# A change to a kernel

A Trainium2 kernel in raw Bass. Each change is traced through the code before it is run; then its result is given, and at the end why.

## The inputs

The reference program's inputs, by name, type and shape:

~~~text
L0_attn_x: float32 [16, 512, 128]
L0_attn_Wq: float32 [128, 128]
L0_attn_bq: float32 [128]
L0_attn_Wk: float32 [128, 128]
L0_attn_bk: float32 [128]
L0_attn_Wv: float32 [128, 128]
L0_attn_bv: float32 [128]
L0_attn_Wo: float32 [128, 128]
L0_attn_bo: float32 [128]
L0_attn_R: float32 [8, 8]
L0_ffn_rms_w: float32 [128]
L0_ffn_gate_w: float32 [8, 128]
L0_ffn_W1: float32 [8, 128, 512]
L0_ffn_b1: float32 [8, 512]
L0_ffn_W2: float32 [8, 512, 128]
L0_ffn_b2: float32 [8, 128]
L1_attn_W_DQ: float32 [64, 8]
L1_attn_W_UQ: float32 [8, 64]
L1_attn_W_DKV: float32 [128, 8]
L1_attn_W_UKV: float32 [16, 128]
L1_attn_W_QR: float32 [64, 8]
L1_attn_W_KR: float32 [64, 8]
L1_attn_W_O: float32 [8, 8]
L1_attn_q_norm_w: float32 [8]
L1_attn_k_norm_w: float32 [8]
L1_ffn_centroids: float32 [8, 128]
L1_ffn_w1: float32 [8, 128, 512]
L1_ffn_b1: float32 [8, 512]
L1_ffn_w2: float32 [8, 512, 128]
L1_ffn_b2: float32 [8, 128]
L1_ffn_gamma: float32 [8, 128]
L1_ffn_beta: float32 [8, 128]
~~~

## The kernel

This version passes the check below. Parts that the changes do not touch are left out, as marked.

~~~python
from contextlib import ExitStack
import numpy as np
import concourse.bass as bass
from concourse import mybir
F32 = mybir.dt.float32
BF16 = mybir.dt.bfloat16
I32 = mybir.dt.int32
ALU = mybir.AluOpType
ACT = mybir.ActivationFunctionType
AX_X = mybir.AxisListType.X
P = 128
D = 128
SEQ = 512
BATCHES = 16
TPB = SEQ // P
TILES = BATCHES * TPB
HEADS = 16
HD = D // HEADS
PAIRS = HEADS // 2
QUADS = HEADS // 4
E = 8
F = 512
FC = F // P
SLOT_TILES = TILES + E
HEAD = 2
X_LOADS = 4
LOW = -1e30
PARTS = [(0, 0), (1, 0), (2, 0), (0, 1), (1, 1), (0, 2)]
K_STACK = len(PARTS) * HD
K_FULL = K_STACK + 3
ARENA = 17200
LN_EPS = 1e-5
RMS_EPS0 = 1e-6
RMS_EPS1 = 1.1920929e-07
FFN_EPS1 = 1e-5
def expert_of(eng, reg, table, tile):
    eng.reg_load(reg, table[0:1, bass.ds(tile, 1)])
    return eng.snap(reg, min_val=0, max_val=E - 1)
class Count:
    def __init__(self, handle, per, head=HEAD):
        self.handle, self.per, self.head = handle, per, head
    def at(self, k, c):
        return k * self.per + (self.per * self.head + c)
    def start(self, eng):
        eng.sem_inc(self.handle, self.per * self.head)
def steps(eng, items, depth, body, peel=0):
    begin = max(depth + depth % 2, peel)
    turns = (items - begin) // 2
    flags = lambda t: [0 <= t - s < items for s in range(depth + 1)]
    for t in range(begin):
        body(t, t % 2, t // 2, flags(t))
    if turns == 1:
        for u in range(2):
            body(begin + u, u, begin // 2, flags(begin + u))
    elif turns > 1:
        with eng.Fori(0, turns) as turn:
            for u in range(2):
                body(turn * 2 + (begin + u), u, turn + begin // 2, [True] * (depth + 1))
    for t in range(begin + 2 * turns, items + depth):
        body(t, t % 2, t // 2, flags(t))
def build(nc, x, Wq, bq, Wk, bk, Wv, bv, Wo, bo, R, rms_w, gate_w, W1, b1, W2, b2,
# ... lines 62 to 64 left out
    with ctx:
        def sb(name, shape, dt=F32):
            return ctx.enter_context(nc.sbuf_tensor(name, shape, dt))
        def sem(name):
            return ctx.enter_context(nc.semaphore(name))
        def count(name, per=1, head=HEAD):
            return Count(sem(name), per, head)
        bank = [ctx.enter_context(nc.psum_tensor(f"bank{i}", [P, 512], F32)) for i in range(8)]
        sorted_x = nc.dram_tensor("sorted_x", (SLOT_TILES * P, D), F32, kind="Internal").ap()
        sorted_y = nc.dram_tensor("sorted_y", (SLOT_TILES * P, D), F32, kind="Internal").ap()
        parts_d = [nc.dram_tensor(f"parts_d{u}", (P, 6, SEQ), BF16, kind="Internal").ap() for u in range(2)]
        mrow_d = [nc.dram_tensor(f"mrow_d{h}", (24, SEQ), BF16, kind="Internal").ap() for h in range(2)]
        X = sb("X", [P, TILES, D])
        W1s = sb("W1s", [P, E * F])
# ... lines 79 to 81 left out
        b2bc = sb("b2bc", [P, E * D])
# ... lines 83 to 108 left out
        PROJ = sb("PROJ", [P, 4 * P])
        nrm8 = sb("nrm8", [HD, 2])
        kwbc = sb("kwbc", [P, HD])
        MV = sb("MV", [P, TILES, 2])
        RS = sb("RS", [P, TILES])
        R2 = sb("R2", [P, TILES])
        tmp64 = sb("tmp64", [P, 4, TILES])
        LG = sb("LG", [P, TILES, E])
# ... lines 117 to 122 left out
        EID = sb("EID", [P, SLOT_TILES], I32)
        POS = sb("POS", [P, TILES], I32)
        SC = sb("SC", [P, TILES])
        xs = sb("xs", [P, 2, TPB * D])
# ... lines 127 to 134 left out
        def carve(n, dt=F32):
            a = at_[0]
            at_[0] += n
            assert at_[0] <= ARENA, at_[0]
            v = arena[:, a:a + n]
            return v if dt == F32 else v.bitcast(dt)
# ... lines 141 to 147 left out
        xin = [carve(P) for _ in range(2)]
        xinT = [carve(P) for _ in range(2)]
        hs = [carve(F) for _ in range(2)]
        hb = [carve(F) for _ in range(2)]
        ha = [carve(F) for _ in range(2)]
        ys = [carve(D) for _ in range(2)]
# ... lines 154 to 164 left out
        MX = carve(HEADS * TPB)
# ... lines 166 to 192 left out
        cD = [{n: count(f"{n}_l{l}") for n in ("d_T", "d_xT", "d_h", "d_hs", "d_hT", "d_hb", "d_ha", "d_y",
                                               "d_ys")} for l in range(2)]
        s_xin = [[count(f"slots_in_l{l}_{u}", 16) for u in range(2)] for l in range(2)]
        s_yout = [[count(f"slots_out_l{l}_{u}", 16) for u in range(2)] for l in range(2)]
# ... lines 197 to 222 left out
        }
        tiles_of = lambda k: bass.ds(k * TPB, TPB)
        v3 = lambda ap, n: ap.rearrange("p (t c) -> p t c", t=n)
        N_W = 16 * 25
        block = ctx.enter_context(nc.Block())
        @block.sync
        def _(sp):
            for c in counts_by_engine["sp"]:
                c.start(sp)
            small = [
                (wn[:, 0, :], Wq), (wn[:, 1, :], Wk), (wn[:, 2, :], Wv), (wn[:, 3, :], Wo),
                (vecs[:, 0:1], bq.unsqueeze(1)), (vecs[:, 1:2], bk.unsqueeze(1)), (vecs[:, 2:3], rms_w.unsqueeze(1)),
                (bvo[:, 0, :], bv.partition_broadcast(P)), (bvo[:, 1, :], bo.partition_broadcast(P)),
                (Rn[:, :], R), (gln[:, 0, :], gate_w), (gln[:, 1, :], centroids),
# ... lines 237 to 239 left out
                (wsm[0:64, 0, HD:2 * HD], W_QR), (wsm[0:64, 0, 2 * HD:3 * HD], W_KR), (wsm[0:HD, 4, 0:HD], W_O),
                (nrm8[:, 0:1], q_norm_w.unsqueeze(1)), (kwbc[:, :], k_norm_w.partition_broadcast(P)),
                (b1L[0][:, :], b1.rearrange("e (c f) -> (e c) f", c=FC)),
            ]
            assert 16 * len(small) == N_W
            xt = x.rearrange("b (t p) d -> p (b t) d", p=P)
            n_x = TILES // X_LOADS
            def load_x(i):
                sp.dma_start(X[:, i * n_x:(i + 1) * n_x, :], xt[:, i * n_x:(i + 1) * n_x, :]).then_inc(s_x[i], 16)
            load_x(0)
            for dst, src in small:
                sp.dma_start(dst, src).then_inc(s_w, 16)
            for i in range(1, X_LOADS):
                load_x(i)
            sp.wait_ge(s_cst, 1)
            zt = sorted_x.rearrange("(n p) d -> n p d", p=P)
            for n in range(SLOT_TILES // TPB):
                sp.dma_start(zt[n * TPB:(n + 1) * TPB].rearrange("t p d -> p t d"),
                             zeros512[:, :].rearrange("p (t d) -> p t d", t=TPB)).then_inc(s_zd, 16)
            for e in range(0, E, 2):
                sp.dma_start(W1s[:, e * F:(e + 2) * F].rearrange("p (e f) -> p e f", e=2),
                             W1[e:e + 2].rearrange("e d f -> d e f")).then_inc(s_wf0, 16)
                sp.dma_start(W2s[:, e * F:(e + 2) * F].rearrange("p (ec d) -> p ec d", ec=2 * FC),
                             W2[e:e + 2].rearrange("e (c p) d -> p (e c) d", p=P)).then_inc(s_wf0, 16)
            sp.dma_start(b2bc[:, :].rearrange("p (e d) -> p e d", e=E), b2.partition_broadcast(P)).then_inc(s_wf0, 16)
            def expert_io(l):
                for u in range(2):
                    sp.wait_ge(s_scat[l][u].handle, s_scat[l][u].at(BATCHES // 2 - 1, 64))
                def step(t, u, half, active):
                    if active[0]:
                        sp.wait_ge(cD[l]["d_T"].handle, cD[l]["d_T"].at(t - 2, 1))
                        sp.dma_start(xin[u], sorted_x[bass.ds(t * P, P), :]).then_inc(s_xin[l][u].handle, 16)
                    if active[4]:
                        w = u
                        sp.wait_ge(cD[l]["d_ys"].handle, cD[l]["d_ys"].at(t - 4, 1))
                        sp.dma_start(sorted_y[bass.ds((t - 4) * P, P), :], ys[w]).then_inc(s_yout[l][w].handle, 16)
                steps(sp, SLOT_TILES, 4, step)
            sp.wait_ge(cC["c_x"].handle, cC["c_x"].at(BATCHES - 1, 1))
            expert_io(0)
            sp.wait_ge(cD[0]["d_y"].handle, cD[0]["d_y"].at(SLOT_TILES - 1, 1))
            sp.wait_ge(cD[0]["d_ys"].handle, cD[0]["d_ys"].at(SLOT_TILES - 1, 1))
            for e in range(0, E, 2):
                sp.dma_start(W1s[:, e * F:(e + 2) * F].rearrange("p (e f) -> p e f", e=2),
                             w1[e:e + 2].rearrange("e d f -> d e f")).then_inc(s_wf1, 16)
                sp.dma_start(W2s[:, e * F:(e + 2) * F].rearrange("p (ec d) -> p ec d", ec=2 * FC),
                             w2[e:e + 2].rearrange("e (c p) d -> p (e c) d", p=P)).then_inc(s_wf1, 16)
            sp.dma_start(b2bc[:, :].rearrange("p (e d) -> p e d", e=E), fb2.partition_broadcast(P)).then_inc(s_wf1, 16)
            sp.dma_start(b1L[1][:, :], fb1.rearrange("e (c f) -> (e c) f", c=FC)).then_inc(s_wf1, 16)
            sp.wait_ge(s_one, 1)
            def attention_io(t, u, half, active):
                b, w = t - 1, (u + 1) % 2
                if active[0]:
                    sp.wait_ge(cF["f_p2"].handle, cF["f_p2"].at(t, 1))
                    sp.wait_ge(cF["f_p3"].handle, cF["f_p3"].at(t, 1))
                    for h in range(2):
                        sp.wait_ge(s_stack[u][h].handle, s_stack[u][h].at(half - 1, 384))
                    sp.dma_start(parts_d[u], parts[:, :, :]).then_inc(s_parts[u].handle, 16)
                    sp.wait_ge(s_parts[u].handle, s_parts[u].at(half, 16))
                def stack(h):
                    src = parts_d[u].rearrange("(pair par d) s t -> par s d pair t", par=2, d=HD)
                    for par in range(2):
                        for r, (pq, pk) in enumerate(PARTS):
                            rows = slice(64 * par + HD * r, 64 * par + HD * r + HD)
                            sp.dma_start(qst[u][rows, 4 * h:4 * h + 4, :], src[par][pq][:, 4 * h:4 * h + 4, :]) \
                                .then_inc(s_stack[u][h].handle, 16)
                            sp.dma_start(kst[u][rows, 4 * h:4 * h + 4, :], src[par][3 + pk][:, 4 * h:4 * h + 4, :]) \
                                .then_inc(s_stack[u][h].handle, 16)
                def mrows(k, w, h):
                    sp.wait_ge(cF["f_mTc"].handle, cF["f_mTc"].at(k, h + 1))
                    sp.wait_ge(s_mrl[h].handle, s_mrl[h].at(k - 1, 32))
                    sp.dma_start(mrow_d[h], mrowT[h][0:24, :]).then_inc(s_mrw[h].handle, 16)
                    sp.wait_ge(s_mrw[h].handle, s_mrw[h].at(k, 16))
                    src = mrow_d[h].rearrange("(s pair par) t -> par s pair t", pair=4, par=2)
                    for par in range(2):
                        rows = slice(64 * par + K_STACK, 64 * par + K_FULL)
                        sp.dma_start(qst[w][rows, 4 * h:4 * h + 4, :], src[par]).then_inc(s_mrl[h].handle, 16)
# ... lines 316 to 331 left out
            def store(t, u, half, active):
                sp.wait_ge(cG[1].handle, cG[1].at(t, 1))
                sp.dma_start(od[:, tiles_of(t), :], X[:, tiles_of(t), :]).then_inc(s_out, 16)
            steps(sp, BATCHES, 0, store)
            sp.wait_ge(s_out, 16 * BATCHES)
        @block.gpsimd
        def _(pool):
# ... lines 339 to 373 left out
            def scatter(l, k, u, half):
                pool.nop(nofuse=True)
                for t in range(TPB):
                    g.indirect_dma_start(sorted_x[:, :], bass.IndirectOffsetOnAxis(ap=idx[:, u, t:t + 1], axis=0),
                                         xr[:, u, t * D:(t + 1) * D], None).then_inc(s_scat[l][u].handle, 16)
            def scaled_rows(k, u):
                g.tensor_tensor(v3(xr[:, u, :], TPB), v3(xs[:, u, :], TPB),
                                R2[:, tiles_of(k)].unsqueeze(2).to_broadcast([P, TPB, D]), ALU.mult)
                return g.tensor_copy(idx[:, u, :], POS[:, tiles_of(k)])
            pool.wait_ge(s_route, 1)
            pool.wait_ge(s_zd, 16 * (SLOT_TILES // TPB))
            def layer0(t, u, half, active):
                pool.wait_ge(cC["c_xs"].handle, cC["c_xs"].at(t, 1))
                pool.wait_ge(s_scat[0][u].handle, s_scat[0][u].at(half - 1, 64))
                scaled_rows(t, u).then_inc(cC["c_xr"].handle, 1)
                pool.wait_ge(cC["c_xr"].handle, cC["c_xr"].at(t, 1))
                scatter(0, t, u, half)
            steps(pool, BATCHES, 0, layer0, 2)
            def gather(l):
                for u in range(2):
                    pool.wait_ge(s_yout[l][u].handle, s_yout[l][u].at(SLOT_TILES // 2 - 1, 16))
                    pool.wait_ge(s_scat[l][u].handle, s_scat[l][u].at(BATCHES // 2 - 1, 64))
                def step(t, u, half, active):
                    pool.wait_ge(cG[l].handle, cG[l].at(t - 2, 1))
                    pool.wait_ge(s_gat[l][u].handle, s_gat[l][u].at(half - 1, 64))
                    pool.nop(nofuse=True)
                    g.tensor_copy(idx[:, u, :], POS[:, tiles_of(t)]).then_inc(c_idx[l].handle, 1)
                    pool.wait_ge(c_idx[l].handle, c_idx[l].at(t, 1))
                    pool.nop(nofuse=True)
                    for j in range(TPB):
                        g.indirect_dma_start(yg[:, u, j * D:(j + 1) * D], None, sorted_y[:, :],
                                             bass.IndirectOffsetOnAxis(ap=idx[:, u, j:j + 1], axis=0)) \
                            .then_inc(s_gat[l][u].handle, 16)
# ... lines 407 to 416 left out
            def layer1(t, u, half, active):
# ... lines 418 to 424 left out
                if active[0]:
# ... lines 426 to 428 left out
                    g.tensor_tensor(X[:, tiles_of(t), :], X[:, tiles_of(t), :], v3(xs[:, u, :], TPB),
                                    ALU.add).then_inc(cF["f_xadd"].handle, 1)
                    pool.wait_ge(cF["f_xr"].handle, cF["f_xr"].at(t, 1))
                    scatter(1, t, u, half)
                    pool.wait_ge(cF["f_Ae"].handle, cF["f_Ae"].at(t, 5))
                    pool.wait_ge(cF["f_ms"].handle, cF["f_ms"].at(t - 1, 1))
                    qk = raw[:, :, 0:256]
                    g.tensor_tensor(v3(sq, TPB), qk, qk, ALU.mult).then_inc(cF["f_sq"].handle, 1)
                    pool.wait_ge(cF["f_kn0"].handle, cF["f_kn0"].at(t, 1))
                    k3 = kn.rearrange("p (n d) -> p n d", d=HD)
# ... lines 439 to 455 left out
        def _(dve):
# ... lines 457 to 460 left out
            def tt(out, a, b, op):
                return v.tensor_tensor(out, a, b, op)
# ... lines 463 to 482 left out
            v.tensor_copy(wrep[:, 7, :], bank[2][:, 0:P]).then_inc(s_set_dv, 1)
            rcol = bank[2][:, P:P + HD].unsqueeze(1).to_broadcast([P, HEADS, HD])
            b3 = lambda ap: ap.rearrange("p (h d) -> p h d", h=HEADS)
            tt(b3(Rblk[:, :]), rcol, b3(blk[:, :]), ALU.mult)
            v.tensor_scalar(vecs[:, 3:4], bank[2][:, 136:137], HD ** -0.5, None, ALU.mult)
# ... lines 488 to 494 left out
            def stats_of_batch(k):
                for t in range(TPB):
                    v.bn_stats(st6[:, t, :], X[:, k * TPB + t, :])
                dve.drain()
                for t in range(TPB):
                    v.bn_aggr(mv4[:, t, :], st6[:, t, :])
                dve.drain()
                return v.tensor_copy(MV[:, tiles_of(k), :], mv4[:, :, :])
            n_sqrt = [0]
            def rsqrt64(dst, src):
                dve.drain()
                v.tensor_copy(tmp64[:, 0, :], src).then_inc(s_stat, 1)
                n_sqrt[0] += 1
                dve.wait_ge(s_sq, n_sqrt[0])
                v.reciprocal(dst, tmp64[:, 1, :])
                dve.drain()
                tt(tmp64[:, 2, :], dst, dst, ALU.mult)
                dve.drain()
                tt(tmp64[:, 2, :], tmp64[:, 2, :], src, ALU.mult)
                dve.drain()
                v.tensor_scalar(tmp64[:, 2, :], tmp64[:, 2, :], -0.5, 1.5, ALU.mult, ALU.add)
                dve.drain()
                tt(dst, dst, tmp64[:, 2, :], ALU.mult)
                dve.drain()
            def norms(eps2):
                dve.drain()
                v.tensor_scalar(tmp64[:, 3, :], MV[:, :, 1], LN_EPS, None, ALU.add)
                rsqrt64(RS[:, :], tmp64[:, 3, :])
                tt(tmp64[:, 3, :], RS[:, :], RS[:, :], ALU.mult)
                dve.drain()
                tt(tmp64[:, 3, :], tmp64[:, 3, :], MV[:, :, 1], ALU.mult)
                dve.drain()
                v.tensor_scalar(tmp64[:, 3, :], tmp64[:, 3, :], eps2, None, ALU.add)
                rsqrt64(R2[:, :], tmp64[:, 3, :])
            def normalize(k, u):
                for t in range(TPB):
                    ins = v.tensor_scalar(xs[:, u, t * D:(t + 1) * D], X[:, k * TPB + t, :],
                                          MV[:, k * TPB + t, 0:1], RS[:, bass.ds(k * TPB + t, 1)],
                                          ALU.subtract, ALU.mult)
                return ins
            def logits(l):
                c = cB[l]
                def step(t, u, half, active):
                    if active[0]:
                        dve.wait_ge(c["b_T"].handle, c["b_T"].at(t - 2, 1))
                        normalize(t, u).then_inc(c["b_xs"].handle, 1)
                    if active[1]:
                        w = (u + 1) % 2
                        dve.wait_ge(c["b_lg"].handle, c["b_lg"].at(t - 1, 1))
                        v.tensor_copy(LG[:, tiles_of(t - 1), :],
                                      v3(bank[2 + w][:, 0:TPB * E], TPB)).then_inc(c["b_lgc"].handle, 1)
                steps(dve, BATCHES, 1, step)
            n_pe = [0]
            def route(l):
                dve.drain()
                if l == 0:
                    tt(LG[:, :, :], LG[:, :, :], R2[:, :].unsqueeze(2).to_broadcast([P, TILES, E]), ALU.mult)
                    dve.drain()
                m = tmp64[:, 0, :]
                v.tensor_reduce(m, LG[:, :, :], AX_X, ALU.max)
                dve.drain()
                bc = lambda a: a.unsqueeze(2).to_broadcast([P, TILES, E])
                t3 = lambda i: rt[:, i, :].rearrange("p (t e) -> p t e", e=E)
                tt(t3(0), LG[:, :, :], bc(m), ALU.is_ge)
                dve.drain()
                tt(t3(0), t3(0), iotaE[:, :].unsqueeze(1).to_broadcast([P, TILES, E]), ALU.mult)
                dve.drain()
                v.tensor_reduce(tmp64[:, 1, :], t3(0), AX_X, ALU.max)
                if l == 0:
                    tt(t3(1), LG[:, :, :], bc(m), ALU.subtract)
                    dve.drain()
                    v.tensor_copy(t3(2), t3(1)).then_inc(s_rt_dv, 1)
# ... lines 567 to 573 left out
                if l == 0:
                    v.tensor_reduce(tmp64[:, 3, :], t3(2), AX_X, ALU.add)
                else:
                    v.tensor_scalar(tmp64[:, 3, :], tmp64[:, 2, :], 1.0, None, ALU.add)
                dve.drain()
                v.reciprocal(SC[:, :], tmp64[:, 3, :])
                dve.wait_ge(s_rt_pe, l + 1)
                cnt, rank = bank[0][:, :], bank[1][:, :]
                cum = rt[:, 1, :]
                v.tensor_tensor_scan(cum, ones512[:, :], cnt, 0.0, ALU.mult, ALU.add)
                dve.drain()
                cum3 = cum.rearrange("p (e t) -> p e t", e=E)
# ... lines 586 to 623 left out
            for i in range(X_LOADS):
                dve.wait_ge(s_x[i], 16)
                first = i * (BATCHES // X_LOADS)
                steps(dve, BATCHES // X_LOADS, 0, lambda t, u, half, active, first=first: stats_of_batch(t + first))
            norms(RMS_EPS0)
            logits(0)
            route(0)
            dve.wait_ge(s_wf0, 16 * 9)
            v.tensor_scalar(W1s[:, :], W1s[:, :], vecs[:, 2:3], None, ALU.mult)
            def attention0(t, u, half, active):
                c = cC
# ... lines 635 to 639 left out
                if active[1]:
                    dve.wait_ge(c["c_qkv"].handle, c["c_qkv"].at(t - 1, 1))
                    dve.wait_ge(c["c_kv"].handle, c["c_kv"].at(t - 3 + 0, 1))
                    tt(v3(v_s[w], TPB), v3(bank[3][:, :], TPB),
                       bvo[:, 0, :].unsqueeze(1).to_broadcast([P, TPB, D]), ALU.add).then_inc(c["c_v"].handle, 1)
                if active[2]:
                    k = t - 2
                    dve.wait_ge(c["c_exp"].handle, c["c_exp"].at(k, 1))
                    q3 = qp.rearrange("p (n d) -> p n d", d=HD)
                    v.tensor_reduce(qs, q3, AX_X, ALU.add)
                    dve.drain()
                    v.tensor_scalar(qs, qs, 1e-8, None, ALU.add)
                    dve.drain()
                    v.reciprocal(qr, qs)
                    dve.drain()
                    dve.wait_ge(c["c_qzT"].handle, c["c_qzT"].at(k - 1, 1))
                    tt(qz.rearrange("p (n d) -> p n d", d=HD), q3,
                       qr.unsqueeze(2).to_broadcast([P, TPB * HEADS, HD]), ALU.mult).then_inc(c["c_qz"].handle, 1)
                    dve.wait_ge(c["c_kv"].handle, c["c_kv"].at(k, 1))
                    tt(kvm, bank[7][:, 0:P], blk[:, :], ALU.mult).then_inc(c["c_kvm"].handle, 1)
                    dve.wait_ge(c["c_qzT"].handle, c["c_qzT"].at(k, 1))
                    v.tensor_copy(qzT, bank[6][:, :]).then_inc(c["c_qzTc"].handle, 1)
                    dve.wait_ge(c["c_kvo"].handle, c["c_kvo"].at(k, 1))
                    v.tensor_copy(kvo, bank[7][:, P:2 * P]).then_inc(c["c_kvoc"].handle, 1)
                    dve.wait_ge(c["c_o"].handle, c["c_o"].at(k, 1))
                    tt(v3(ot, TPB), v3(bank[0][:, :], TPB),
                       bvo[:, 1, :].unsqueeze(1).to_broadcast([P, TPB, D]), ALU.add)
                    dve.drain()
                    tt(X[:, tiles_of(k), :], X[:, tiles_of(k), :], v3(ot, TPB), ALU.add) \
                        .then_inc(c["c_x"].handle, 1)
            steps(dve, BATCHES, 2, attention0)
            def experts(l):
                c = cD[l]
                def step(t, u, half, active):
                    if active[1]:
                        k, w = t - 1, (u + 1) % 2
                        e = expert_of(dve, dve_e, EID, k)
                        dve.wait_ge(c["d_hT"].handle, c["d_hT"].at(k, 1))
                        dve.wait_ge(c["d_ha"].handle, c["d_ha"].at(k - 2, 1))
                        tt(v3(hb[w], FC), v3(bank[3 + w][:, :], FC),
                           b1T[:, bass.ds(e * FC, FC)].unsqueeze(2).to_broadcast([P, FC, P]), ALU.add) \
                            .then_inc(c["d_hb"].handle, 1)
                    if active[3]:
                        k, w = t - 3, (u + 1) % 2
                        dve.wait_ge(c["d_y"].handle, c["d_y"].at(k, 1))
                        dve.wait_ge(s_yout[l][w].handle, s_yout[l][w].at(half + u - 3, 16))
                        e = expert_of(dve, dve_e, EID, k)
                        tt(ys[w], bank[5 + w][:, 0:D], b2bc[:, bass.ds(e * D, D)], ALU.add) \
                            .then_inc(c["d_ys"].handle, 1)
                steps(dve, SLOT_TILES, 3, step)
            def combine(l, with_stats):
                def step(t, u, half, active):
                    dve.wait_ge(s_gat[l][u].handle, s_gat[l][u].at(half, 64))
                    if l == 1:
                        dve.wait_ge(cF["f_fin"].handle, cF["f_fin"].at(t, 1))
                    for j in range(TPB):
                        ins = v.scalar_tensor_tensor(out=X[:, t * TPB + j, :], in0=yg[:, u, j * D:(j + 1) * D],
                                                     scalar=SC[:, bass.ds(t * TPB + j, 1)], op0=ALU.mult,
                                                     in1=X[:, t * TPB + j, :], op1=ALU.add)
                    ins.then_inc(cG[l].handle, 1)
                    if with_stats:
                        dve.drain()
                        stats_of_batch(t)
                steps(dve, BATCHES, 0, step)
            experts(0)
            combine(0, True)
            norms(FFN_EPS1)
            logits(1)
            route(1)
            dve.wait_ge(s_wf1, 16 * 10)
            dve.wait_ge(s_set_pe, 4)
            v.tensor_copy(rt[:, 0, 0:E * FC], bank[1][:, 0:E * FC])
            dve.drain()
            tt(b1T[:, :], rt[:, 0, 0:E * FC], bank[2][:, 0:E * FC], ALU.add)
            for e in range(E):
                ins = v.tensor_scalar(W1s[:, e * F:(e + 1) * F], W1s[:, e * F:(e + 1) * F],
                                      gbT[:, e:e + 1], None, ALU.mult)
            ins.then_inc(s_f1, 1)
            s_items = [(h, qt) for h in range(HEADS) for qt in range(TPB)]
            def attention1(t, u, half, active):
# ... lines 720 to 722 left out
                def at(name, i, n):
                    dve.wait_ge(c[name].handle, c[name].at(i, n))
                def maximum(n):
                    h, qt = s_items[n]
                    width = (qt + 1) * P
                    at("f_S", b, n + 1)
                    at("f_mx", b, n - 1)
                    dve.nop(nofuse=True)
                    v.tensor_tensor_reduce(out=junk[:, n % 2, 0:width], in0=bank[n % 2][:, 0:width],
                                           in1=maskS[:, SEQ - width:], scale=1.0, scalar=3 * LOW,
                                           op0=ALU.add, op1=ALU.max, accum_out=MX[:, qt * HEADS + h:qt * HEADS + h + 1]) \
                        .then_inc(c["f_mx"].handle, 1)
                def max_parts(h):
# ... lines 736 to 747 left out
                    dve.drain()
                    tt(mp[:, :, 2, :], r[1], mp[:, :, 1, :], ALU.subtract).then_inc(c["f_mp"].handle, 1)
                def prepare(n):
                    if n == 0:
# ... lines 752 to 754 left out
                    if n == 20:
                        at("f_sq", a, 1)
                        v.tensor_reduce(ms, sq.rearrange("p (n d) -> p n d", d=HD), AX_X, ALU.add)
                        dve.drain()
                        v.tensor_scalar(ms, ms, 1.0 / HD, RMS_EPS1, ALU.mult, ALU.add).then_inc(c["f_ms"].handle, 1)
                    if n == 26:
                        at("f_ln", a, 1)
# ... lines 762 to 776 left out
                    if n in (40, 46):
# ... lines 778 to 781 left out
                        if i == 0:
                            v.scalar_tensor_tensor(out=r1[:, 0, :], in0=src, scalar=vecs[:, 3:4], op0=ALU.mult,
                                                   in1=parts[:, 0, :], op1=ALU.subtract).then_inc(c["f_r1"].handle, 1)
                        else:
                            tt(r1[:, 1, :], src, parts[:, 3, :], ALU.subtract).then_inc(c["f_r1"].handle, 1)
                def normalized_output(qd):
                    at("f_OT", k, qd + 1)
                    o4 = bank[7][:, :].rearrange("p (t j r) -> p t j r", t=TPB, r=32)
                    v.reciprocal(rden.rearrange("p (t j) -> p t j", t=TPB), o4[:, :, :, HD])
                    dve.drain()
                    if qd == 0:
                        at("f_fin", k - 1, 1)
                    tt(att.rearrange("p (t g j d) -> p t g j d", t=TPB, g=QUADS, d=HD)[:, :, qd],
                       o4[:, :, :, 0:HD], rden.rearrange("p (t j) -> p t j", t=TPB).unsqueeze(3)
                       .to_broadcast([P, TPB, 4, HD]), ALU.mult).then_inc(c["f_att"].handle, 1)
                for n in range(64):
                    if active[0]:
# ... lines 799 to 807 left out
                if active[2]:
                    normalized_output(3)
            steps(dve, BATCHES, 2, attention1)
            experts(1)
            combine(1, False)
        @block.scalar
        def _(act):
# ... lines 815 to 817 left out
            def root(n):
                act.wait_ge(s_stat, n)
                s.activation(tmp64[:, 1, :], tmp64[:, 0, :], ACT.Sqrt).then_inc(s_sq, 1)
            def transposed(l):
                c = cB[l]
                def step(t, u, half, active):
                    act.wait_ge(c["b_T"].handle, c["b_T"].at(t, 1))
                    act.wait_ge(c["b_lg"].handle, c["b_lg"].at(t - 2, 1))
                    s.copy(xT[:, u, :], bank[u][:, :]).then_inc(c["b_xT"].handle, 1)
                steps(act, BATCHES, 0, step)
            root(1)
            root(2)
# ... lines 830 to 832 left out
            def attention0(t, u, half, active):
                c = cC
                if active[0]:
                    act.wait_ge(c["c_T"].handle, c["c_T"].at(t, 1))
                    act.wait_ge(c["c_qkv"].handle, c["c_qkv"].at(t - 1, 1))
                    s.copy(xT[:, 0, :], bank[0][:, :]).then_inc(c["c_xT"].handle, 1)
                    act.wait_ge(c["c_qkv"].handle, c["c_qkv"].at(t, 1))
                    act.wait_ge(c["c_proj"].handle, c["c_proj"].at(t - 1, 1))
                    s.activation(qT, bank[1][:, :], ACT.Identity, bias=vecs[:, 0:1])
                    s.activation(qsq, bank[1][:, :], ACT.Square, bias=vecs[:, 0:1])
                    s.activation(kT, bank[2][:, :], ACT.Identity, bias=vecs[:, 1:2])
                    s.activation(ksq, bank[2][:, :], ACT.Square, bias=vecs[:, 1:2]).then_inc(c["c_qk"].handle, 1)
                if active[1]:
                    k = t - 1
                    act.wait_ge(c["c_proj"].handle, c["c_proj"].at(k, 1))
                    act.wait_ge(c["c_kv"].handle, c["c_kv"].at(k - 1, 1))
                    act.wait_ge(c["c_qz"].handle, c["c_qz"].at(k - 1, 1))
                    s.activation(kp, bank[5][:, :], ACT.Exp)
                    s.activation(qp, bank[4][:, :], ACT.Exp).then_inc(c["c_exp"].handle, 1)
            steps(act, BATCHES, 1, attention0)
            def experts(l, func):
                c = cD[l]
                def step(t, u, half, active):
                    if active[0]:
                        act.wait_ge(c["d_T"].handle, c["d_T"].at(t, 1))
                        act.wait_ge(c["d_h"].handle, c["d_h"].at(t - 2, 1))
                        s.copy(xinT[u], bank[0][:, u * P:u * P + P]).then_inc(c["d_xT"].handle, 1)
                        act.wait_ge(c["d_h"].handle, c["d_h"].at(t, 1))
                        act.wait_ge(c["d_hT"].handle, c["d_hT"].at(t - 2, 1))
                        s.copy(hs[u], bank[1 + u][:, :]).then_inc(c["d_hs"].handle, 1)
                    if active[1]:
                        k, w = t - 1, (u + 1) % 2
                        act.wait_ge(c["d_hb"].handle, c["d_hb"].at(k, 1))
                        act.wait_ge(c["d_y"].handle, c["d_y"].at(k - 2, 1))
                        s.activation(ha[w], hb[w], func).then_inc(c["d_ha"].handle, 1)
                steps(act, SLOT_TILES, 1, step)
            experts(0, ACT.Silu)
            root(3)
            root(4)
            transposed(1)
            act.wait_ge(s_rt_dv, 3)
            s.activation(tmp64[:, 2, :], tmp64[:, 2, :], ACT.Exp, scale=-1.0).then_inc(s_rt_ac, 1)
            act.wait_ge(s_route, 2)
            def attention1(t, u, half, active):
                c = cF
                a, b, k = t, t - 1, t - 2
                w = (u + 1) % 2
                def at(name, i, n):
                    act.wait_ge(c[name].handle, c[name].at(i, n))
                def prepare(n):
                    if n == 1:
                        at("f_A", a, 1)
                        at("f_A", a - 1, 5)
                        s.copy(xT[:, 0, :], bank[6][:, :]).then_inc(c["f_Ae"].handle, 1)
                    if n in (4, 7, 10, 13):
                        j = (n - 4) // 3
                        at("f_A", a, j + 2)
                        if j == 0:
                            at("f_kn", a - 1, 1)
                            at("f_qn", a - 1, 1)
                            at("f_va", a - 1, 1)
                        s.copy(raw[:, j, :], bank[6][:, 0:384])
                        s.copy(vst[:, j, :], bank[6][:, 384:512]).then_inc(c["f_Ae"].handle, 1)
                    if n == 23:
                        at("f_ms", a, 1)
# ... lines 898 to 900 left out
                    if n in (39, 45):
# ... lines 902 to 907 left out
                        else:
                            s.copy(parts[:, 3, :], bank[6][:, :]).then_inc(cF["f_p1"].handle, 1)
                    if n == 50:
                        at("f_r1", a, 2)
                        s.copy(parts[:, 1, :], r1[:, 0, :])
                        s.copy(parts[:, 4, :], r1[:, 1, :]).then_inc(c["f_p2"].handle, 1)
                def max_rows(h):
                    at("f_mT", b, h + 1)
                    act.wait_ge(s_mrw[h].handle, s_mrw[h].at(b - 1, 16))
                    s.copy(mrowT[h][0:24, :], bank[7][:, 0:256].bitcast(BF16)[0:24, :]) \
                        .then_inc(c["f_mTc"].handle, 1)
# ... lines 919 to 935 left out
            def evacuate_output(act, at, k, qd):
                at("f_PV", k, 16 * qd + 16)
                at("f_OT", k, qd)
                s.copy(OTs, bank[4 + qd % 2][:, :]).then_inc(cF["f_O"].handle, 1)
            steps(act, BATCHES, 2, attention1)
            experts(1, ACT.Relu)
        @block.tensor
        def _(pe):
# ... lines 944 to 946 left out
            pe_e = [pe.alloc_register(f"pe_expert{i}") for i in range(2)]
            def product(out, lhsT, rhs, start=True, stop=True, skip=False):
                return mm(out, lhsT, rhs, start=start, stop=stop, skip_group_check=skip)
            def transpose(out, in_, n=P):
                return nc.tensor.transpose(out, in_, ident[0:n, 0:n])
# ... lines 952 to 964 left out
            product(bank[2][:, P:P + HD], wsm[0:HD, 1, :], Rn[:, :])
            product(bank[2][:, 136:137], wsm[0:HD, 1, :], nrm8[:, 0:1]).then_inc(s_set_pe, 1)
            pe.wait_ge(s_set_dv, 3)
            product(bank[3][:, P:2 * P], wrep[:, 2, :], wrep[:, 3, :])
            product(bank[3][:, 2 * P:3 * P], wrep[0:64, 5, :], wrep[0:64, 4, :])
            product(bank[3][:, 3 * P:4 * P], wrep[:, 2, :], wrep[:, 7, :])
            product(bank[3][:, 0:P], wrep[0:64, 0, :], wrep[0:64, 1, :]).then_inc(s_set_pe, 1)
            def logits(l):
                c = cB[l]
                def step(t, u, half, active):
                    if active[0]:
                        pe.wait_ge(c["b_xs"].handle, c["b_xs"].at(t, 1))
                        pe.wait_ge(c["b_xT"].handle, c["b_xT"].at(t - 2, 1))
                        for j in range(TPB):
                            ins = transpose(bank[u][:, j * P:(j + 1) * P], xs[:, u, j * D:(j + 1) * D])
                        ins.then_inc(c["b_T"].handle, 1)
                    if active[1]:
                        k, w = t - 1, (u + 1) % 2
                        pe.wait_ge(c["b_xT"].handle, c["b_xT"].at(k, 1))
                        pe.wait_ge(c["b_lgc"].handle, c["b_lgc"].at(k - 2, 1))
                        for j in range(TPB):
                            ins = product(bank[2 + w][:, j * E:(j + 1) * E], xT[:, w, j * P:(j + 1) * P], glT[:, l, :])
                        ins.then_inc(c["b_lg"].handle, 1)
                steps(pe, BATCHES, 1, step)
            def route(l):
                pe.wait_ge(s_rt_dv, 2 * l + 2)
                oh = ohE[:, :, :].rearrange("p e t -> p (e t)")
                product(bank[0][:, :], onesb[:, :], oh)
                product(bank[1][:, :], tri[:, :], oh).then_inc(s_rt_pe, 1)
            pe.wait_ge(s_set_dv, 4)
            logits(0)
            route(0)
            pe.wait_ge(s_route, 1)
            def attention0(t, u, half, active):
                c = cC
                if active[0]:
# ... lines 1001 to 1007 left out
                    pe.wait_ge(c["c_v"].handle, c["c_v"].at(t - 1, 1))
                    product(bank[1][:, :], wT[:, 0, :], xT[:, 0, :])
                    product(bank[2][:, :], wT[:, 1, :], xT[:, 0, :])
                    for j in range(TPB):
                        ins = product(bank[3][:, j * P:(j + 1) * P], xT[:, 0, j * P:(j + 1) * P], wT[:, 2, :])
                    ins.then_inc(c["c_qkv"].handle, 1)
                if active[1]:
# ... lines 1015 to 1017 left out
                    for bk_, a, b in ((4, qT, qsq), (5, kT, ksq)):
                        for j in range(TPB):
                            cols = slice(j * P, (j + 1) * P)
                            product(bank[bk_][:, cols], a[:, cols], Rblk[:, :], stop=False)
                            ins = product(bank[bk_][:, cols], b[:, cols], sqblk[:, :], start=False)
                    ins.then_inc(c["c_proj"].handle, 1)
                if active[2]:
# ... lines 1025 to 1028 left out
                    for j in range(TPB):
                        cols = slice(j * P, (j + 1) * P)
                        ins = product(bank[7][:, 0:P], v_s[w][:, cols], kp[:, cols], start=(j == 0), stop=(j == TPB - 1))
                    ins.then_inc(c["c_kv"].handle, 1)
                    pe.wait_ge(c["c_qz"].handle, c["c_qz"].at(k, 1))
                    pe.wait_ge(c["c_qzTc"].handle, c["c_qzTc"].at(k - 1, 1))
                    for j in range(TPB):
                        ins = transpose(bank[6][:, j * P:(j + 1) * P], qz[:, j * P:(j + 1) * P])
                    ins.then_inc(c["c_qzT"].handle, 1)
                    pe.wait_ge(c["c_kvm"].handle, c["c_kvm"].at(k, 1))
                    product(bank[7][:, P:2 * P], kvm, wT[:, 3, :]).then_inc(c["c_kvo"].handle, 1)
                    pe.wait_ge(c["c_kvoc"].handle, c["c_kvoc"].at(k, 1))
                    pe.wait_ge(c["c_qzTc"].handle, c["c_qzTc"].at(k, 1))
                    if active[0]:
                        pe.wait_ge(c["c_xT"].handle, c["c_xT"].at(t, 1))
                    for j in range(TPB):
                        ins = product(bank[0][:, j * P:(j + 1) * P], qzT[:, j * P:(j + 1) * P], kvo)
                    ins.then_inc(c["c_o"].handle, 1)
            steps(pe, BATCHES, 2, attention0)
            def experts(l):
                c = cD[l]
                def step(t, u, half, active):
                    w = (u + 1) % 2
                    if active[0]:
                        pe.wait_ge(s_xin[l][u].handle, s_xin[l][u].at(half, 16))
                        pe.wait_ge(c["d_xT"].handle, c["d_xT"].at(t - 2, 1))
                        transpose(bank[0][:, u * P:u * P + P], xin[u]).then_inc(c["d_T"].handle, 1)
                    if active[3]:
                        k = t - 3
                        e = expert_of(pe, pe_e[1], EID, k)
                        pe.wait_ge(c["d_ha"].handle, c["d_ha"].at(k, 1))
                        pe.wait_ge(c["d_ys"].handle, c["d_ys"].at(k - 2, 1))
                        for j in range(FC):
                            ins = product(bank[5 + w][:, 0:D], ha[w][:, j * P:(j + 1) * P],
                                          W2s[:, bass.ds(e * (FC * D) + j * D, D)], start=(j == 0), stop=(j == FC - 1))
                        ins.then_inc(c["d_y"].handle, 1)
                    if active[0]:
                        e = expert_of(pe, pe_e[0], EID, t)
                        pe.wait_ge(c["d_xT"].handle, c["d_xT"].at(t, 1))
                        pe.wait_ge(c["d_hs"].handle, c["d_hs"].at(t - 2, 1))
                        product(bank[1 + u][:, :], xinT[u], W1s[:, bass.ds(e * F, F)]).then_inc(c["d_h"].handle, 1)
                    if active[1]:
                        k = t - 1
                        pe.wait_ge(c["d_hs"].handle, c["d_hs"].at(k, 1))
                        pe.wait_ge(c["d_hb"].handle, c["d_hb"].at(k - 2, 1))
                        for j in range(FC):
                            ins = transpose(bank[3 + w][:, j * P:(j + 1) * P], hs[w][:, j * P:(j + 1) * P])
                        ins.then_inc(c["d_hT"].handle, 1)
                steps(pe, SLOT_TILES, 3, step)
            pe.wait_ge(cC["c_x"].handle, cC["c_x"].at(BATCHES - 1, 1))
            experts(0)
            logits(1)
            route(1)
            pe.wait_ge(s_route, 2)
            pe.wait_ge(s_wf1, 16 * 10)
            transpose(bank[1][:, 0:E * FC], b1L[1][:, :], E * FC)
            for e in range(E):
                for j in range(FC):
                    ins = product(bank[2][:, e * FC + j:e * FC + j + 1], W1s[:, e * F + j * P:e * F + (j + 1) * P],
                                  gbT[:, E + e:E + e + 1])
            ins.then_inc(s_set_pe, 1)
            pe.wait_ge(s_f1, 1)
            s_items = [(h, qt) for h in range(HEADS) for qt in range(TPB)]
            def attention1(t, u, half, active):
                c = cF
                a, b, k = t, t - 1, t - 2
                w = (u + 1) % 2
                def at(name, i, n):
                    pe.wait_ge(c[name].handle, c[name].at(i, n))
                def prepare(n):
                    if n == 0:
                        at("f_xs", a, 1)
                        at("f_r1", a - 1, 2)
                        for j in range(TPB):
                            ins = transpose(bank[6][:, j * P:(j + 1) * P], xs[:, u, j * D:(j + 1) * D])
                        ins.then_inc(c["f_A"].handle, 1)
                    if n in (3, 6, 9, 12):
                        j = n // 3 - 1
                        at("f_Ae", a, j + 1)
                        product(bank[6][:, :], xT[:, 0, j * P:(j + 1) * P], PROJ[:, :]).then_inc(c["f_A"].handle, 1)
                    if n in (38, 44):
                        if n == 38:
# ... lines 1111 to 1120 left out
                def score(n):
                    h, qt = s_items[n]
                    r = slice(64 * (h % 2), 64 * (h % 2) + K_STACK)
                    if n in (0, 32):
                        pe.wait_ge(s_stack[w][n // 32].handle, s_stack[w][n // 32].at(half + u - 1, 384))
                    at("f_mx", b, n - 1)
                    product(bank[n % 2][:, 0:(qt + 1) * P], qst[w][r, h // 2, qt * P:(qt + 1) * P],
                            kst[w][r, h // 2, 0:(qt + 1) * P]).then_inc(c["f_S"].handle, 1)
                def score_T(n):
                    pair, kt, par = n // 8, (n % 8) // 2, n % 2
                    r = slice(64 * par, 64 * par + K_FULL)
                    if n in (0, 32):
                        pe.wait_ge(s_mrl[n // 32].handle, s_mrl[n // 32].at(k, 32))
                    at("f_P", k, n - 1)
                    wide = SEQ - kt * P
                    product(bank[2 + par][:, 0:wide], kst[u][r, pair, kt * P:(kt + 1) * P],
                            qst[u][r, pair, kt * P:SEQ], stop=False)
                    product(bank[2 + par][:, 0:P], identb[:, :], maskT[:, :], start=False).then_inc(c["f_ST"].handle, 1)
                def values(n):
                    pair, kt, par = n // 8, (n % 8) // 2, n % 2
# ... lines 1141 to 1153 left out
                def output_T(qd):
                    at("f_O", k, qd + 1)
                    at("f_att", k, qd)
                    if qd == 0:
                        at("f_mTc", k, 2)
                    elif active[1]:
                        at("f_mTc", b, 1)
                    for j in range(TPB):
                        ins = transpose(bank[7][:, j * P:(j + 1) * P], OTs[:, j * P:(j + 1) * P])
                    ins.then_inc(c["f_OT"].handle, 1)
                def max_rows(h):
                    at("f_mp", b, h + 1)
                    at("f_mTc", b - 1 + h, 2 - h)
                    if active[2]:
                        at("f_att", k, 1 if h == 0 else 4)
                    mp = mparts[:, 96 * h:96 * h + 96].rearrange("p (q s) -> p q s", q=TPB)
                    pb = bank[7][:, 0:256].bitcast(BF16)
                    for q in range(TPB):
                        ins = nc.tensor.transpose(pb[0:24, q * P:(q + 1) * P], mp[:, q, :], identb[:, :])
                    ins.then_inc(c["f_mT"].handle, 1)
# ... lines 1174 to 1195 left out
_INS = ['L0_attn_x', 'L0_attn_Wq', 'L0_attn_bq', 'L0_attn_Wk', 'L0_attn_bk', 'L0_attn_Wv', 'L0_attn_bv', 'L0_attn_Wo',
# ... lines 1197 to 1200 left out
def kernel(**inputs):
# ... lines 1202 to 1206 left out
    for name in _INS:
        a = np.ascontiguousarray(inputs[name])
        arrays[f"in_{name}"] = a
        args.append(nc.dram_tensor(f"in_{name}", a.shape, mybir.dt.from_np(a.dtype), kind="ExternalInput").ap())
    args.append(nc.dram_tensor("out_x", (BATCHES, SEQ, D), F32, kind="ExternalOutput").ap())
# ... lines 1212 to 1215 left out
~~~

## The check

Each version is built for the chip and then run in the instruction-level simulator with its race detector on. The run must end, and the outputs must be finite and agree with the reference within bounds. A version can fail by a data race, a semaphore race, a deadlock, NaN or inf, wrong values, a read of memory that it has not written, or a refusal by the build. The simulator fills memory that was never written with NaN and refuses most reads of bytes that still belong to an earlier tile.

## Change 1, to the kernel above

~~~diff
--- before.py
+++ after.py
@@ -269,11 +269,11 @@
                     if active[0]:
                         sp.wait_ge(cD[l]["d_T"].handle, cD[l]["d_T"].at(t - 2, 1))
                         sp.dma_start(xin[u], sorted_x[bass.ds(t * P, P), :]).then_inc(s_xin[l][u].handle, 16)
-                    if active[4]:
-                        w = u
-                        sp.wait_ge(cD[l]["d_ys"].handle, cD[l]["d_ys"].at(t - 4, 1))
-                        sp.dma_start(sorted_y[bass.ds((t - 4) * P, P), :], ys[w]).then_inc(s_yout[l][w].handle, 16)
-                steps(sp, SLOT_TILES, 4, step)
+                    if active[5]:
+                        w = (u + 1) % 2
+                        sp.wait_ge(cD[l]["d_ys"].handle, cD[l]["d_ys"].at(t - 5, 1))
+                        sp.dma_start(sorted_y[bass.ds((t - 5) * P, P), :], ys[w]).then_inc(s_yout[l][w].handle, 16)
+                steps(sp, SLOT_TILES, 5, step)
             sp.wait_ge(cC["c_x"].handle, cC["c_x"].at(BATCHES - 1, 1))
             expert_io(0)
             sp.wait_ge(cD[0]["d_y"].handle, cD[0]["d_y"].at(SLOT_TILES - 1, 1))
@@ -527,11 +527,10 @@
                 v.tensor_scalar(tmp64[:, 3, :], tmp64[:, 3, :], eps2, None, ALU.add)
                 rsqrt64(R2[:, :], tmp64[:, 3, :])
             def normalize(k, u):
-                for t in range(TPB):
-                    ins = v.tensor_scalar(xs[:, u, t * D:(t + 1) * D], X[:, k * TPB + t, :],
-                                          MV[:, k * TPB + t, 0:1], RS[:, bass.ds(k * TPB + t, 1)],
-                                          ALU.subtract, ALU.mult)
-                return ins
+                over = lambda a: a.to_broadcast([P, TPB, D])
+                tt(v3(xs[:, u, :], TPB), X[:, tiles_of(k), :], over(MV[:, tiles_of(k), 0:1]), ALU.subtract)
+                dve.drain()
+                return tt(v3(xs[:, u, :], TPB), v3(xs[:, u, :], TPB), over(RS[:, tiles_of(k)].unsqueeze(2)), ALU.mult)
             def logits(l):
                 c = cB[l]
                 def step(t, u, half, active):
@@ -671,22 +670,22 @@
             def experts(l):
                 c = cD[l]
                 def step(t, u, half, active):
-                    if active[1]:
-                        k, w = t - 1, (u + 1) % 2
+                    if active[2]:
+                        k = t - 2
                         e = expert_of(dve, dve_e, EID, k)
                         dve.wait_ge(c["d_hT"].handle, c["d_hT"].at(k, 1))
                         dve.wait_ge(c["d_ha"].handle, c["d_ha"].at(k - 2, 1))
-                        tt(v3(hb[w], FC), v3(bank[3 + w][:, :], FC),
+                        tt(v3(hb[u], FC), v3(bank[3 + u][:, :], FC),
                            b1T[:, bass.ds(e * FC, FC)].unsqueeze(2).to_broadcast([P, FC, P]), ALU.add) \
                             .then_inc(c["d_hb"].handle, 1)
-                    if active[3]:
-                        k, w = t - 3, (u + 1) % 2
+                    if active[4]:
+                        k = t - 4
+                        e = expert_of(dve, dve_e, EID, k)
                         dve.wait_ge(c["d_y"].handle, c["d_y"].at(k, 1))
-                        dve.wait_ge(s_yout[l][w].handle, s_yout[l][w].at(half + u - 3, 16))
-                        e = expert_of(dve, dve_e, EID, k)
-                        tt(ys[w], bank[5 + w][:, 0:D], b2bc[:, bass.ds(e * D, D)], ALU.add) \
+                        dve.wait_ge(s_yout[l][u].handle, s_yout[l][u].at(half - 3, 16))
+                        tt(ys[u], bank[5 + u][:, 0:D], b2bc[:, bass.ds(e * D, D)], ALU.add) \
                             .then_inc(c["d_ys"].handle, 1)
-                steps(dve, SLOT_TILES, 3, step)
+                steps(dve, SLOT_TILES, 4, step)
             def combine(l, with_stats):
                 def step(t, u, half, active):
                     dve.wait_ge(s_gat[l][u].handle, s_gat[l][u].at(half, 64))
@@ -853,19 +852,21 @@
             def experts(l, func):
                 c = cD[l]
                 def step(t, u, half, active):
+                    w = (u + 1) % 2
                     if active[0]:
                         act.wait_ge(c["d_T"].handle, c["d_T"].at(t, 1))
                         act.wait_ge(c["d_h"].handle, c["d_h"].at(t - 2, 1))
                         s.copy(xinT[u], bank[0][:, u * P:u * P + P]).then_inc(c["d_xT"].handle, 1)
-                        act.wait_ge(c["d_h"].handle, c["d_h"].at(t, 1))
-                        act.wait_ge(c["d_hT"].handle, c["d_hT"].at(t - 2, 1))
-                        s.copy(hs[u], bank[1 + u][:, :]).then_inc(c["d_hs"].handle, 1)
                     if active[1]:
-                        k, w = t - 1, (u + 1) % 2
+                        act.wait_ge(c["d_h"].handle, c["d_h"].at(t - 1, 1))
+                        act.wait_ge(c["d_hT"].handle, c["d_hT"].at(t - 3, 1))
+                        s.copy(hs[w], bank[1 + w][:, :]).then_inc(c["d_hs"].handle, 1)
+                    if active[2]:
+                        k = t - 2
                         act.wait_ge(c["d_hb"].handle, c["d_hb"].at(k, 1))
                         act.wait_ge(c["d_y"].handle, c["d_y"].at(k - 2, 1))
-                        s.activation(ha[w], hb[w], func).then_inc(c["d_ha"].handle, 1)
-                steps(act, SLOT_TILES, 1, step)
+                        s.activation(ha[u], hb[u], func).then_inc(c["d_ha"].handle, 1)
+                steps(act, SLOT_TILES, 2, step)
             experts(0, ACT.Silu)
             root(3)
             root(4)
@@ -1053,28 +1054,29 @@
                         pe.wait_ge(s_xin[l][u].handle, s_xin[l][u].at(half, 16))
                         pe.wait_ge(c["d_xT"].handle, c["d_xT"].at(t - 2, 1))
                         transpose(bank[0][:, u * P:u * P + P], xin[u]).then_inc(c["d_T"].handle, 1)
-                    if active[3]:
-                        k = t - 3
+                    if active[4]:
+                        k = t - 4
                         e = expert_of(pe, pe_e[1], EID, k)
                         pe.wait_ge(c["d_ha"].handle, c["d_ha"].at(k, 1))
                         pe.wait_ge(c["d_ys"].handle, c["d_ys"].at(k - 2, 1))
                         for j in range(FC):
-                            ins = product(bank[5 + w][:, 0:D], ha[w][:, j * P:(j + 1) * P],
+                            ins = product(bank[5 + u][:, 0:D], ha[u][:, j * P:(j + 1) * P],
                                           W2s[:, bass.ds(e * (FC * D) + j * D, D)], start=(j == 0), stop=(j == FC - 1))
                         ins.then_inc(c["d_y"].handle, 1)
-                    if active[0]:
-                        e = expert_of(pe, pe_e[0], EID, t)
-                        pe.wait_ge(c["d_xT"].handle, c["d_xT"].at(t, 1))
-                        pe.wait_ge(c["d_hs"].handle, c["d_hs"].at(t - 2, 1))
-                        product(bank[1 + u][:, :], xinT[u], W1s[:, bass.ds(e * F, F)]).then_inc(c["d_h"].handle, 1)
                     if active[1]:
                         k = t - 1
+                        e = expert_of(pe, pe_e[0], EID, k)
+                        pe.wait_ge(c["d_xT"].handle, c["d_xT"].at(k, 1))
+                        pe.wait_ge(c["d_hs"].handle, c["d_hs"].at(k - 2, 1))
+                        product(bank[1 + w][:, :], xinT[w], W1s[:, bass.ds(e * F, F)]).then_inc(c["d_h"].handle, 1)
+                    if active[2]:
+                        k = t - 2
                         pe.wait_ge(c["d_hs"].handle, c["d_hs"].at(k, 1))
                         pe.wait_ge(c["d_hb"].handle, c["d_hb"].at(k - 2, 1))
                         for j in range(FC):
-                            ins = transpose(bank[3 + w][:, j * P:(j + 1) * P], hs[w][:, j * P:(j + 1) * P])
+                            ins = transpose(bank[3 + u][:, j * P:(j + 1) * P], hs[u][:, j * P:(j + 1) * P])
                         ins.then_inc(c["d_hT"].handle, 1)
-                steps(pe, SLOT_TILES, 3, step)
+                steps(pe, SLOT_TILES, 4, step)
             pe.wait_ge(cC["c_x"].handle, cC["c_x"].at(BATCHES - 1, 1))
             experts(0)
             logits(1)
~~~

### Trace

1. The diff, hunk by hunk.
 - `expert_io`: the store of `ys` moves from tile t-4 to t-5, slot `w=(u+1)%2`, depth 5. It touches `ys`, `sorted_y`, `s_yout`, `d_ys`.
 - `normalize`: four `tensor_scalar` calls become two `tt` over `xs[:, u, :]` with broadcast `MV` and `RS`, and a drain between them.
 - DVE `experts`: the `hb` add moves to t-2 (`bank[3+u]`), and the `ys` add to t-4 (`bank[5+u]`). The `s_yout` index becomes `half - 3`, depth 4.
 - ACT `experts`: `xinT` stays at t, `hs` moves to t-1 (`bank[1+w]`), `ha` to t-2, depth 2.
 - PE `experts`: the transpose into `bank[0]` stays at t, h moves to t-1, hT to t-2, y to t-4, depth 4.

2. Trip counts, SLOT_TILES = 72.
 - Depth 5: begin = 6, turns = 33, tail t = 72..76. The last store is tile 71 at t = 76.
 - Depth 4: begin 4, turns 34, tail 72..75.
 - Depth 2: begin 2, turns 35, tail 72, 73.
 Every begin is even, so u = t % 2 and half = t // 2 hold inside the Fori. Every tile is handled once in each stage.

3. Store slots. Tile t-5 has parity (u+1)%2, so `ys[w]` and `s_yout[l][w]` name the right slot. On DVE, tile k = t-4 has parity u and index half-2 on that slot. The preceding store there has index half-3, and `s_yout[l][u].at(half - 3, 16)` asks for exactly that one. At t=4 it is at(-1,16) = -16+32+16 = 32, the start value, so it passes. At t=6 it is at(0,16) = 48, the first store on slot 0. Each slot ends with 36 stores, and `gather` waits at(35,16) = 608 = 32 + 36*16. One store per slot is in flight, so no foreign increment can satisfy the wait.

4. `normalize`. `MV[:, tiles_of(k), 0:1]` is [128,4,1] and broadcasts to [128,4,128]; `RS[:, tiles_of(k)].unsqueeze(2)` does the same. The shapes match `X[:, tiles_of(k), :]` and `v3(xs)`. The second op reads `xs` written by the first on the same engine. The Trainium skill's page on VectorE perf modes says a same-engine read-after-write is unsafe without a semaphore or similar; here `dve.drain()` stands between them. The arithmetic order, subtract then multiply, is kept. All operands are in SBUF from partition 0. `b_T.at(t - 2, 1)` still precedes the overwrite of `xs`. The broadcast change is sound in `logits`; the caller in attention0 is left out, and nothing is concluded about it.

5. Buffer reuse, by tile k.
 - `hs`: ACT at t waits `d_hT.at(t - 3, 1)`, which is k-2 for k = t-1. At t=1, at(-2,1) = 1 against start 2.
 - `bank[1+w]`: PE waits `d_hs` at k-2.
 - `bank[3+u]`: PE waits `d_hb` at k-2.
 - `hb[u]`: DVE waits `d_ha` at k-2.
 - `ha[u]`: ACT waits `d_y` at k-2.
 - `bank[5+u]`: PE waits `d_ys` at k-2.
 - `xinT[u]`: ACT at t waits `d_h` at t-2.
 - `xin[u]`: SP waits `d_T` at t-2.
 Each names the previous user of the same slot, and each of these banks is used by one tile parity only.

6. Is there a cycle? Take t = 10.
 - PE waits `d_xT(8)`: ACT step 8, after `d_h(6)` of PE step 7.
 - PE waits `d_ha(6)`: ACT step 8, after `d_hb(6)` of DVE step 8, after `d_hT(6)` of PE step 8.
 - PE waits `d_xT(9)`: ACT step 9, after `d_h(7)` of PE step 8.
 - PE waits `d_hs(8)`: ACT step 9, after `d_h(8)` of PE step 9.
 - SP step 10 waits `d_ys(5)`: DVE step 9, after `d_y(5)` of PE step 9, which needs the load of tile 9 from SP step 9.
 All of these point to earlier steps, so nothing circular appears.

7. Bank 0 is the one bank shared by both parities: `transpose(bank[0][:, u * P:u * P + P], xin[u])` against ACT's `s.copy(xinT[u], bank[0][:, u * P:u * P + P])`. Is transpose(t+1) ordered after the copy of tile t? Before the change, PE step t contained `pe.wait_ge(c["d_xT"].handle, c["d_xT"].at(t, 1))` ahead of h(t), so the copy had finished before step t+1 began. That wait has moved with h to k = t-1. In step t PE now waits only for d_xT(t-2) and d_xT(t-1).

8. Does some other wait order it? At t = 0 PE issues transpose(0), and no other stage is active. At t = 1 PE waits `s_xin[1]` at(0,16) = 48 and `d_xT.at(-1, 1)` = 2, which is the start value, then writes bank 0 columns 128..255. ACT at step 0 waits d_T(0) and reads bank 0 columns 0..127. SP issues load 1 after `d_T.at(-1,1)` = 2, also met at the start. No edge ties copy(0) to transpose(1) in either direction.

9. Middle trip, transpose(11) against copy(10). PE has waited d_xT(9), d_hs(8), d_ha(6), d_hb(6) and d_ys(4). The latest ACT point among these is hs(8) in ACT step 9, which precedes copy(10) in ACT step 10. Load 11 waits only d_T(9). The pair is unordered on every trip where both run. The columns are disjoint, but all 128 partitions of one bank are shared. The Trainium skill's PSUM page says a TensorE write and a ScalarE read on one bank and quadrant collide even at disjoint columns, and must be guarded by bank.

10. Remaining ends. Both layers use the same `experts`, so the pair also occurs in layer 1. The bank 0 users after the loop, in `logits(1)`, follow `b_xs`, which comes after combine and norms. Those need all `ys` and thus every copy.

11. Weighing. Indices, parities, start values and drains close, and no wait cycle was found. The lost order is the bank 0 pair: PE writes tile t+1's half while ACT may be reading tile t's half, with no semaphore between them from the first two tiles onward. Byte ranges do not overlap, so values would probably stay right in a simulator; the expected report is a PSUM bank conflict between TensorE and ScalarE, first in layer 0's `experts`. The remaining doubt is whether the two accesses are flagged at bank level.

Verdict before the run: it fails with a data race (chance of passing: 16 in 100).

### Result

The version failed with a data race.

~~~text
PsumBankConflict: PSUM bank conflict (core 0): Activation READ(bank0) and the earlier PE WRITE(bank0) both use PSUM bank 0, partitions 0-31, and nothing orders them: the earlier instruction is PE instruction #774 and engine Activation is only synchronized with PE instructions through #773.
Prior Instruction I-11978 :  PE Matmult wait:S[d_xT_l0]>=2 out=[dt.float32@bank0_set+128:[[512, 128], [1, 128]]] in=[dt.float32@ident_set:[[128, 128], [1, 128]], dt.float32@arena_set+128:[[17200, 128], [1, 128]]] start_tensor_calc=True stop_tensor_calc=True is_transpose=True tile_size=(128, 128) tile_position=(0, 0)  update:S[d_T_l0]++1
Current Instruction I-8145 : ACT TensorCopy wait:S[d_h_l0]>=1 out=[dt.float32@arena_set+256:[[17200, 128], [1, 128]]] in=[dt.float32@bank0_set:[[512, 128], [1, 128]]]  update:S[d_xT_l0]++1
~~~

## Trying a fix

Steps 7 and 8 already found this. PE's transpose of tile 1 (`bank0_set+128`, `d_xT_l0` >=2, the start value) meets ACT's copy of tile 0 (`d_h_l0` >=1) in bank 0. The transpose must wait for the preceding copy; other pipeline banks keep one tile parity.

~~~diff
--- before.py
+++ after.py
@@ -1053,5 +1053,5 @@
                     if active[0]:
                         pe.wait_ge(s_xin[l][u].handle, s_xin[l][u].at(half, 16))
-                        pe.wait_ge(c["d_xT"].handle, c["d_xT"].at(t - 2, 1))
+                        pe.wait_ge(c["d_xT"].handle, c["d_xT"].at(t - 1, 1))
                         transpose(bank[0][:, u * P:u * P + P], xin[u]).then_inc(c["d_T"].handle, 1)
                     if active[4]:
~~~

Transpose t now follows copy t-1, and copy t follows transpose t through `d_T`, so bank 0 alternates in both layers. Tile 0 asks for 2, the start value. Copy t-1 needs `d_h` of t-3 from PE step t-2, so no cycle arises. No count or space changes. The remaining risk is a fault in layer 1 or the left-out callers of `normalize`, which the early stop hid; that weighs little. Chance of passing: 89 in 100.

The patched version passed the check.

The pass confirms that the moved wait removes the reported bank 0 conflict and that no second fault in this check lay behind it; the patched version was not run on a chip. It cures the fault and keeps the skew. It gives up the overlap of `transpose` t, and of the y stage behind it, with copy t-1. "The transpose must wait" is too strong: a separate bank for each parity would also keep the two apart.

## Why change 1 failed

The rule is the one on the Trainium skill's PSUM page: two engines are kept apart by bank and quadrant, not by bytes. Before the change, h(t) followed `pe.wait_ge(c["d_xT"].handle, c["d_xT"].at(t, 1))` in PE's step t, which kept PE off bank 0 until the copy was done. A chip could be harmed too: the page measured a collision error and wrong reads even at disjoint columns. This kernel on a chip: not run.

The trace in hindsight. Steps 7 and 8 hold and decided it. The result settles the doubt of step 11: the checker does flag two accesses at bank level although their columns differ. Step 4 left the caller of `normalize` in the unprinted part of attention0 open; the patched version passed with that hunk in place, but no run tested the hunk alone.

To carry over. When a pipeline stage and its semaphore wait move one step later, check whether that wait also kept two engines apart on a PSUM bank and quadrant that successive tiles share; disjoint columns do not excuse the missing order.
